# A change to a kernel

A Trainium2 kernel in raw Bass. Each change is traced through the code before it is run; then its result is given, and at the end why.

## The inputs

The reference program's inputs, by name, type and shape:

~~~text
L0_attn_hidden_states: float32 [4, 512, 512]
L0_attn_w_q_down: float32 [512, 192]
L0_attn_w_q_up_nope: float32 [192, 4096]
L0_attn_w_q_up_rope: float32 [192, 2048]
L0_attn_w_kv_down: float32 [512, 64]
L0_attn_w_k_rope: float32 [512, 64]
L0_attn_w_uk: float32 [4096, 64]
L0_attn_w_uv: float32 [4096, 64]
L0_attn_w_out: float32 [4096, 512]
L0_ffn_W_base: float32 [512, 512]
L0_ffn_b_base: float32 [512]
L0_ffn_lora_A: float32 [16, 8, 512]
L0_ffn_lora_B: float32 [16, 512, 8]
L0_ffn_router_W: float32 [16, 512]
L0_ffn_router_b: float32 [16]
L0_ffn_domain_prior: float32 [16]
L0_ffn_active: int32 [4]
~~~

## The kernel

This version passes the check below. Parts that the changes do not touch are left out, as marked.

~~~python
from contextlib import ExitStack
import numpy as np
import concourse.bass as bass
from concourse import mybir
F32 = mybir.dt.float32
F32R = mybir.dt.float32r
BF16 = mybir.dt.bfloat16
I32 = mybir.dt.int32
ALU = mybir.AluOpType
ACT = mybir.ActivationFunctionType
AX = mybir.AxisListType.X
P = 128
NB, S, D = 4, 512, 512
ST = S // P
KC = D // P
H = 32
QL, KVL, DN, DR, DV = 192, 64, 128, 64, 128
HD = KVL + DR
HALF = DR // 2
NE, R = 4, 8
NZ = NE * R
EPS_LN = 1e-5
EPS_PRIOR = 1e-12
LORA_SCALE = 16.0 / 8.0
SCORE_SCALE = float(np.float32(1.0) / np.sqrt(np.float32(DN + DR)))
MASKED = -1e30
HIGHEST = 3e38
PAIRS = H // 2
STEPS = 3 * ST
FIRST, DOWN = ST, 2 * ST
OH = D // 2
W0 = OH + NZ + NE
WB = W0 + OH
DC = QL + KVL + DR
UNITS = 5
BODY_PAIRS = 4
BODY = UNITS * BODY_PAIRS
BODIES = PAIRS // BODY_PAIRS
MEMBERS = (
    ((0, 3, 0),),
    ((1, 3, 0),),
    ((0, 2, 0), (0, 0, 384)),
    ((1, 2, 0), (1, 0, 384)),
    ((0, 1, 0), (1, 1, 256)),
)
RING = 4
T_LAG = 3
PV_SLOT = 3
HEAD_BLOCKS = 11
PT_BLOCKS = 2 * HEAD_BLOCKS
OUT_SLOT = {1: 0, 4: 1}
OUT_SLOT_TAIL = {1: 0, 2: 1}
TAIL = UNITS + 1
ACT_BANKS = (0, 2, 4)
ACT_COPIES = (1, 1, 2, 2, 3)
DVE_COPIES = (0, 1, 1, 2, 2)
_INS = ["L0_attn_hidden_states", "L0_attn_w_q_down", "L0_attn_w_q_up_nope", "L0_attn_w_q_up_rope",
        "L0_attn_w_kv_down", "L0_attn_w_k_rope", "L0_attn_w_uk", "L0_attn_w_uv", "L0_attn_w_out",
        "L0_ffn_W_base", "L0_ffn_b_base", "L0_ffn_lora_A", "L0_ffn_lora_B", "L0_ffn_router_W",
        "L0_ffn_router_b", "L0_ffn_domain_prior", "L0_ffn_active"]
def rope_tables():
    f = np.float32
    freqs = f(1.0) / f(10000.0) ** (np.arange(0, DR, 2, dtype=f) / f(DR))
    wavelengths = f(2.0 * np.pi) / freqs
    ramp = np.clip((wavelengths / f(4096.0) - f(1.0)) / f(32.0 - 1.0), f(0.0), f(1.0))
    inv_freq = freqs / (f(1.0) - ramp + ramp * f(40.0))
    angle = np.arange(S, dtype=f)[:, None] * inv_freq[None, :]
    cos = np.cos(angle).astype(f).reshape(ST, P, HALF).transpose(1, 0, 2)
    sin = np.sin(angle).astype(f).reshape(ST, P, HALF).transpose(1, 0, 2)
    return np.ascontiguousarray(cos), np.ascontiguousarray(np.stack([sin, -sin], axis=2))
def build(nc, hidden, w_q_down, w_q_up_nope, w_q_up_rope, w_kv_down, w_k_rope, w_uk, w_uv, w_out,
          W_base, b_base, lora_A, lora_B, router_W, router_b, domain_prior, active,
          rope_cos, rope_sin, out):
    with ExitStack() as ctx:
        def sem(name):
            return ctx.enter_context(nc.semaphore(name))
        sbuf_start = (nc.sbuf_base + 31) // 32 * 32
        sbuf_end = nc.sbuf_usable_end
        cursor = [sbuf_start]
        def place(name, shape, dt, at=None):
            size = int(np.prod(shape[1:])) * mybir.dt.size(dt)
            size = (size + 31) // 32 * 32
            where = cursor if at is None else at
            t = nc.alloc_sbuf_tensor_at(name, list(shape), dt, offset=where[0])
            where[0] += size
            assert where[0] <= sbuf_end, (name, where[0] - sbuf_end)
            return t
        wb_hi = place("wb_hi", [P, KC, WB], F32R)
        wb_lo = place("wb_lo", [P, KC, WB], F32R)
# ... lines 90 to 93 left out
        wq1_lo = place("wq1_lo", [P, H, HD], F32R)
        wq2 = place("wq2", [P, H, HD], F32R)
        x_sb = place("x_sb", [P, ST, D], F32)
        cq_hi = place("cq_hi", [P, 2, S], F32R)
        cq_lo = place("cq_lo", [P, 2, S], F32R)
        kT_hi = place("kT_hi", [P, S], F32R)
        kT_lo = place("kT_lo", [P, S], F32R)
        ckv = place("ckv", [P, ST, KVL], F32)
        cos_sb = place("cos_sb", [P, ST, HALF], F32)
        sin_sb = place("sin_sb", [P, ST, 2, HALF], F32)
        ident = place("ident", [P, P], F32)
        mask = place("mask", [P, S], F32)
        small = place("small", [P, 60], F32)
        def columns(at, n):
            return small[:, at:at + n]
        prior_row, three_halves = columns(9, 4), columns(0, 1)
        logit, neg_logit_max, logit_exp, logit_sum = columns(13, 4), columns(17, 1), columns(18, 4), columns(22, 1)
        inv_logit_sum, alpha = columns(23, 1), columns(24, 4)
        neg_max = columns(28, 2 * RING).rearrange("p (r m) -> p r m", m=2)
        row_sum = columns(36, 2 * RING).rearrange("p (r m) -> p r m", m=2)
        inv_sum = columns(44, 2 * RING).rearrange("p (r m) -> p r m", m=2)
        ones, eps, minus_half = columns(52, 2), columns(54, 1), columns(55, 1)
        wait_slots = small[0:1, 56:60]
        region_a = [cursor[0]]
        wo_hi = place("wo_hi", [P, PAIRS, D], F32R)
        wo_lo = place("wo_lo", [P, PAIRS, D], F32R)
        region_b0 = cursor[0]
        nope_a = place("nope_a", [P, H, DN], F32, region_a)
        nope_b = place("nope_b", [64, H, DN], F32, region_a)
        nopeT_a = [place(f"nopeT_a{i}", [P, 4, P], F32, region_a) for i in range(2)]
        nopeT_b = [place(f"nopeT_b{i}", [P, 4, 64], F32, region_a) for i in range(2)]
        uk_sb = place("uk_sb", [P, H, KVL], F32, region_a)
        rope_a = place("rope_a", [P, H, DR], F32, region_a)
        rope_bb = place("rope_bb", [P, H, DR], F32, region_a)
        assert region_a[0] <= region_b0
# ... lines 129 to 147 left out
        rb = [region_b0]
        prob = [place(f"prob{i}", [P, S], F32, rb) for i in range(RING)]
        probT = place("probT", [P, PT_BLOCKS, P], F32, rb)
        oT_hi = [place(f"oT_hi{i}", [P, S], F32R, rb) for i in range(3)]
# ... lines 152 to 167 left out
        Y = [ctx.enter_context(nc.psum_tensor(f"Y{i}", [P, 2, 512], F32)) for i in range(2)]
        XZ = [ctx.enter_context(nc.psum_tensor(f"XZ{i}", [P, 2, 512], F32)) for i in range(2)]
        X, Z = [xz[:, 0, :] for xz in XZ], [xz[:, 1, :] for xz in XZ]
# ... lines 171 to 175 left out
        def f32(t):
            return t.bitcast(F32)
# ... lines 178 to 194 left out
        GATHERED = 5 * NE + 1
        def loop(eng, start, end):
            return nc.Fori(start, end, engines=(eng.engine,), hint_back_edge=True)
        def rounds(eng, n, body):
            body(0)
            with loop(eng, 1, n) as i:
                body(i)
        def pipelined(eng, opening, body, between):
            opening()
            body(0)
            between()
            with loop(eng, 1, G4 // 2 - 1) as i:
                body(i)
            body(G4 // 2 - 1)
        def final(g):
            return isinstance(g, int) and g == G4 - 1
        def first(i):
            return isinstance(i, int) and i == 0
        with nc.Block() as block:
# ... lines 214 to 278 left out
                def rotary_hi():
                    act.wait_ge(rope_in, 48)
                    nc.scalar.activation(wq2[:, :, KVL:HD], rope_bb[:], ACT.Copy)
                    nc.scalar.activation(wq1_hi[:, :, KVL:HD], rope_a[:], ACT.Copy).then_inc(rope_hi_set, 1)
                def nopeTa_copy(g, j):
                    act.wait_ge(nopeT_ps, g + 1)
                    nc.scalar.activation(nopeT_a[j][:], nopeTa_ps[j].rearrange("p (h q) -> p h q", h=4),
                                         ACT.Copy).then_inc(nopeTa_set, 1)
# ... lines 287 to 319 left out
                def transpose_nope(g, j):
                    for h in range(4):
                        nc.tensor.transpose(nopeTa_ps[j][:, h * P:(h + 1) * P],
                                            nope_a[:, 4 * g + h, :], ident[:])
                    for h in range(4):
                        last = nc.tensor.transpose(nopeTb_ps[j][:, h * 64:(h + 1) * 64],
                                                   nope_b[:, 4 * g + h, :],
                                                   ident[0:64, 0:64])
                    last.then_inc(nopeT_ps, 1)
# ... lines 329 to 366 left out
            def _(dve):
# ... lines 368 to 374 left out
                def rotary_lo():
                    dve.wait_ge(rope_hi_set, 1)
                    nc.vector.tensor_tensor(wq2[64:P, :, KVL:HD], rope_bb[64:P, :, :], f32(wq2[64:P, :, KVL:HD]), ALU.subtract)
                def nopeTb_copy(g, j):
                    dve.wait_ge(nopeT_ps, g + 1)
                    nc.vector.tensor_copy(nopeT_b[j][:], nopeTb_ps[j][:, 0:256].rearrange("p (h q) -> p h q", h=4)
                                          ).then_inc(nopeTb_set, 1)
# ... lines 382 to 401 left out
                last.then_inc(up_filled, 1)
                nc.vector.tensor_scalar(prior_raw[:], prior_raw[:], EPS_PRIOR, None, ALU.add).then_inc(prior_eps, 1)
                for t in range(ST):
                    dve.wait_ge(x_in[t], 16)
# ... lines 406 to 434 left out
        y_ps, y_added = sem("y_ps"), sem("y_added")
        GROUPS_0, GROUPS = 1 + ST, 3 + ST
        def banks_of(s, opening=False):
            if opening:
                return (Y[1], XZ[1])[s % 2]
            if s >= DOWN:
                return (Y[0], XZ[1])[s % 2]
            return (XZ[1], Y[1], Y[0])[s % 3]
        def attention(b, slot_work, tail):
            for u in range(BODY):
                slot_work(0, u)
            with loop(b[1], 1, BODIES - 1) as g:
                for u in range(BODY):
                    slot_work(g, u)
            for u in range(BODY + tail):
                slot_work(BODIES - 1, u)
        def known(g, u, least):
            return not isinstance(g, int) or BODY * g + u >= least
        def within(g, u, most):
            return not isinstance(g, int) or BODY * g + u <= most
        def output_group(g, p):
            return (BODY_PAIRS // 2) * g + (p - 3 - (p + 1) % 2) // 2
        def output_rows(u):
            p, k = u // UNITS, u % UNITS
            slots = OUT_SLOT if u < BODY else OUT_SLOT_TAIL
            return 2 * ((p + 1) % 2) + slots[k] if k in slots else None
        def oT_buffer(q):
            return 2 if q % 2 else (q // 2) % 2
        def probT_unit(v):
            k = v % UNITS
            if k == UNITS - 1:
                return probT[:].rearrange("p (h s) q -> p h s q", h=2)[:, :, 2:6:3, :]
            at = HEAD_BLOCKS * (k % 2) + k // 2
            return probT[:, at:at + 10:3, :]
        def bank_unit(v):
            if v % UNITS == UNITS - 1:
                return probT_ps[v % 2].rearrange("p (h s q) -> p h s q", h=2, s=2)
            return probT_ps[v % 2].rearrange("p (s q) -> p s q", s=4)
        def copy_probT(eng, do, b, g, v):
            pair = 16 * b + BODY_PAIRS * g + v // UNITS
            eng.wait_ge(probT_done, 80 * b + BODY * g + v + 1)
            if known(g, v, UNITS):
                eng.wait_ge(pv_done, pair)
            if eng.engine == nc.scalar.engine:
                do.activation(probT_unit(v), bank_unit(v), ACT.Copy).then_inc(probT_by_act, 1)
            else:
                do.tensor_copy(probT_unit(v), bank_unit(v)).then_inc(probT_by_dve, 1)
        SLOTS = UNITS * PAIRS
        LAST_PAIR = PAIRS - 1
        with nc.Block() as block:
            @block.sync
            def _(sp):
                def sequence(b, last):
                    if not last:
                        sp.wait_ge(scores_ps, SLOTS * (b + 1))
                        for t in range(ST):
                            sp.dma_start(x_next[:, t, :], hidden[bass.ds(b + 1, 1), t * P:(t + 1) * P, :]
                                         .rearrange("a p d -> (a p) d")).then_inc(x_in[t], 16)
                    for t in range(ST):
                        sp.wait_ge(x_updated, 8 * b + 4 + t + 1)
                        sp.dma_start(out[bass.ds(b, 1), t * P:(t + 1) * P, :].rearrange("a p d -> (a p) d"),
                                     x_sb[:, t, :]).then_inc(x_out[t], 16)
                def load_out(i):
                    for j in range(2):
                        g = 2 * i + j
                        if not first(i):
                            sp.wait_ge(outw_ps, g - 1)
                        rows = bass.ds(g * (4 * DV), 4 * DV)
# ... lines 503 to 507 left out
                with loop(sp, 0, NB - 1) as b:
                    sequence(b, False)
                sequence(NB - 1, True)
                for t in range(ST):
                    sp.wait_ge(x_out[t], 16 * NB)
            @block.gpsimd
            def _(pool):
                def z_constants():
                    for i in range(2):
                        pad = ident[:, 0:2 * (63 - NZ)].rearrange("p (a z) -> p a z", a=2)
                        nc.gpsimd.tensor_tensor(za[i][:, :, NZ + 1:64], pad, pad, ALU.subtract)
                        nc.gpsimd.tensor_tensor(za[i][:, :, NZ], ones, ones, ALU.mult)
                        last = nc.gpsimd.tensor_tensor(zT_lo[i][:], ident[:], ident[:], ALU.subtract)
                    last.then_inc(z_static, 1)
                def rough_deviations(group, s, n):
                    pool.wait_ge(var_set, group + 1)
                    nc.gpsimd.tensor_tensor(var_eps[:, s:s + n], moments[:, s:s + n, 1],
                                            eps.broadcast_to([P, n]), ALU.add).then_inc(eps_added, 1)
                    pool.wait_ge(eps_added, group + 1)
                    nc.gpsimd.tensor_tensor(rough[:, s:s + n], var_eps[:, s:s + n],
                                            minus_half.broadcast_to([P, n]), ALU.pow).then_inc(rough_set, 1)
                def down_deviations(b, s):
                    d, at = 4 * (b + 1) + s - DOWN, slice(s, s + 1)
# ... lines 531 to 536 left out
                    pool.wait_ge(down_newton_set, 4 * d + 2)
                    nc.gpsimd.tensor_tensor(newton[:, at], newton[:, at], minus_half, ALU.mult).then_inc(down_newton_set, 1)
                    pool.wait_ge(down_newton_set, 4 * d + 3)
                    nc.gpsimd.tensor_tensor(newton[:, at], newton[:, at], three_halves, ALU.add).then_inc(down_newton_set, 1)
                    pool.wait_ge(down_newton_set, 4 * d + 4)
                    nc.gpsimd.tensor_tensor(rstd[:, at], newton[:, at], rough[:, at], ALU.mult).then_inc(down_rstd_set, 1)
                def halves(b, n, half):
                    m = 32 * b + 2 * n + half
                    pool.wait_ge(q_rot_set, m + 1)
                    rot = q_tok[:, :, :, KVL:HD].rearrange("p t h (k f) -> p (t h) k f", k=2)
                    nc.gpsimd.tensor_tensor(rot, rot, q_sin[:, :, ::-1, :], ALU.add).then_inc(q_tok_set, 1)
                def steps(b, start, end):
                    group = GROUPS_0 + GROUPS * b
                    if end > FIRST:
                        rough_deviations(group if start == 0 else 0, FIRST, ST)
                    if start == 0:
                        rough_deviations(group + (1 if end > FIRST else 0), 0, 2)
                        pool.wait_ge(y_ps, 32 * b + 29)
                    z_constants()
                    if start == 0:
                        rough_deviations(group + (2 if end > FIRST else 1), 2, 2)
                    if end > DOWN:
                        for t in range(ST):
                            down_deviations(b, DOWN + t)
                        for half in range(2):
                            halves(b + 1, 0, half)
                def attend(b):
                    def work(g, u):
                        if u % UNITS in (0, 2) and within(g, u, UNITS * LAST_PAIR - 1):
                            halves(b, BODY_PAIRS * g + u // UNITS + 1, (u % UNITS) // 2)
                        if within(g, u, SLOTS - 1):
                            n = 80 * b + BODY * g + u
                            pool.wait_ge(inv_sum_set, n + 1)
                            for m, (_, i, c) in enumerate(MEMBERS[u % UNITS]):
                                w = (i + 1) * P
                                last = nc.gpsimd.tensor_tensor(prob[u % RING][:, c:c + w], prob[u % RING][:, c:c + w],
                                                               inv_sum[:, u % RING, m:m + 1].broadcast_to([P, w]),
                                                               ALU.mult)
                            last.then_inc(prob_scaled, 1)
                    attention((b, pool), work, 0)
# ... lines 577 to 583 left out
            def _(pe):
                def transpose_x(b, s):
                    pe.wait_ge(xn_set, 12 * b + 8 + s + 1)
                    for c in range(KC):
                        last = nc.tensor.transpose(X[0][:, c * P:(c + 1) * P],
                                                   xn[s % 2][:, c * P:(c + 1) * P], ident[:])
                    last.then_inc(xT_ps, 1)
# ... lines 591 to 607 left out
                def ffn_products(b, s, half):
                    a, z = ((0, W0), (W0, WB))[half]
                    for c in range(KC):
                        for j, (xt, w) in enumerate(((xT_hi, wb_hi), (xT_hi, wb_lo), (xT_lo, wb_hi))):
                            last = nc.tensor.matmul(banks_of(s, first(b + 1))[:, half, 0:z - a], xt[s % 2][:, c, :], w[:, c, a:z],
                                                    start=(c == 0 and j == 0), stop=(c == KC - 1 and j == 2))
                    if half == 0:
                        last.then_inc(z_ps, 1)
                def down_products(b, s, half):
                    for c in (2 * half, 2 * half + 1):
                        for j, (xt, w) in enumerate(((xT_hi, wd_hi), (xT_hi, wd_lo), (xT_lo, wd_hi))):
                            last = nc.tensor.matmul(banks_of(s, first(b + 1))[:, 0, 0:DC], xt[s % 2][:, c, :], w[:, c, :],
                                                    start=(c == 0 and j == 0), stop=(c == KC - 1 and j == 2))
                    if half:
                        last.then_inc(down_ps, 1)
                def transpose_z(b, s):
                    pe.wait_ge(za_set, 8 * b + 4 + s + 1)
                    nc.tensor.transpose(Z[0][:, 0:P], za[s % 2][:].rearrange("p a z -> p (a z)"),
                                        ident[:]).then_inc(zT_ps, 1)
# ... lines 627 to 636 left out
                def transpose_down(b, s):
                    d = 4 * (b + 1) + s - DOWN
                    pe.wait_ge(down_set, d + 1)
                    pe.wait_ge(k_rot_set, d + 1)
                    for a in range(3):
                        last = nc.tensor.transpose(banks_of(s, first(b + 1))[:, 1, a * P:(a + 1) * P], down[s % 2][:, a, :], ident[:])
                    last.then_inc(ckT_ps, 1)
# ... lines 644 to 653 left out
                def steps(b, start, end):
                    transpose_x(b, start)
                    for s in range(start, end):
                        products = ffn_products if s < DOWN else down_products
                        wait_for_products(b, s, start)
                        products(b, s, 0)
                        if s > start:
                            (transpose_z if s <= DOWN else transpose_down)(b, s - 1)
                        if s + 1 < end:
                            transpose_x(b, s + 1)
                        if start == FIRST:
                            fold_output(s - FIRST)
                        products(b, s, 1)
                        if start < s <= DOWN:
                            lora(b, s - 1)
                    if end == FIRST:
                        transpose_z(b, end - 1)
                        lora(b, end - 1)
                    else:
                        pe.wait_ge(x_updated, 8 * b + 4 + DOWN)
                        if start == FIRST:
                            pe.wait_ge(ckT_hi, ST - 1)
                            pe.wait_ge(ckT_lo, ST - 1)
                        q_products(b + 1, 0, 0, True)
                        transpose_down(b, end - 1)
                        q_transposes(b + 1, 0, 0, True)
                        pe.wait_ge(ckT_hi, 4 * (b + 2))
                        pe.wait_ge(ckT_lo, 4 * (b + 2))
                        q_products(b + 1, 0, 1, False)
                        q_transposes(b + 1, 0, 1, False)
                def q_products(b, n, half, opening):
                    m = 32 * b + 2 * n + half
                    if not opening:
                        pe.wait_ge(q_lat_set, m)
                        pe.wait_ge(q_rot_set, m)
                    cols = [w[:, bass.ds(2 * n, 2), :].rearrange("p h r -> p (h r)") for w in (wq1_hi, wq1_lo, wq2)]
                    for tt in range(2):
                        rows = slice((2 * half + tt) * P, (2 * half + tt + 1) * P)
                        parts = ((cq_hi[:, 0, rows], cols[0]), (cq_hi[:, 0, rows], cols[1]), (cq_lo[:, 0, rows], cols[0]),
                                 (cq_hi[:, 1, rows], cols[2]), (cq_lo[:, 1, rows], cols[2]))
                        for j, (c, w) in enumerate(parts):
                            last = nc.tensor.matmul(q_ps[:, tt * 256:(tt + 1) * 256], c, w, start=(j == 0), stop=(j == 4))
                    last.then_inc(q_done, 1)
                def q_transposes(b, n, half, opening):
                    m = 32 * b + 2 * n + half
                    pe.wait_ge(q_tok_set, m + 1)
                    pe.wait_ge(q_lat_set, m + 1)
                    if not opening:
                        pe.wait_ge(qT_hi_set, m)
                        pe.wait_ge(qT_lo_set, m)
                    for h in range(2):
                        for tt in range(2):
                            last = nc.tensor.transpose(qT_ps[:, (2 * h + tt) * P:(2 * h + tt + 1) * P],
                                                       q_tok[:, tt, h, :], ident[:])
                    last.then_inc(qT_done, 1)
# ... lines 709 to 725 left out
                def bank_copies(b, g, v):
                    pair = 16 * b + BODY_PAIRS * g + v // UNITS
                    return 3 * pair + ACT_COPIES[v % UNITS], 2 * pair + DVE_COPIES[v % UNITS]
                def transpose_probs(b, g, v):
                    pe.wait_ge(prob_scaled, 80 * b + BODY * g + v + 1)
                    if known(g, v, 2):
                        by_act, by_dve = bank_copies(b, g, v - 2)
                        if (v - 2) % UNITS in ACT_BANKS:
                            pe.wait_ge(probT_by_act, by_act)
                        else:
                            pe.wait_ge(probT_by_dve, by_dve)
                    for h, i, c in MEMBERS[v % UNITS]:
                        for j in range(i + 1):
                            at = slice(c + j * P, c + (j + 1) * P)
                            last = nc.tensor.transpose(probT_ps[v % 2][:, at], prob[v % RING][:, at], ident[:])
                    last.then_inc(probT_done, 1)
                def pv(b, g, p):
                    pair = 16 * b + BODY_PAIRS * g + p
                    by_act, by_dve = bank_copies(b, g, UNITS * p + UNITS - 1)
                    pe.wait_ge(probT_by_act, by_act)
                    pe.wait_ge(probT_by_dve, by_dve)
                    if known(g, UNITS * p, UNITS):
                        pe.wait_ge(oT_hi_set, pair)
                        pe.wait_ge(oT_lo_set, pair)
                    runs = ((0, 0, 3, 0), (0, 10, 1, 3), (1, 3, 3, 0), (2, 6, 2, 0), (3, 9, 1, 0))
                    for j, at, n, column in runs:
                        for h in range(2):
                            last = nc.tensor.matmul(o_ps[64 * h:64 * h + 64, column * P:(column + n) * P], ckv[:, j, :],
                                                    probT[:, HEAD_BLOCKS * h + at:HEAD_BLOCKS * h + at + n, :]
                                                    .rearrange("p s q -> p (s q)"), start=(j == 0 and column == 0),
                                                    stop=(j == 3 or column == 3), tile_position=(0, 64 * h),
                                                    skip_group_check=True)
                    last.then_inc(pv_done, 1)
                def output(b, g, p, t):
                    two = output_group(g, p)
                    first_pair = 2 * output_group(0, p)
                    n = 32 * b + 4 * two + t
                    if t == 0:
                        pe.wait_ge(oT_hi_set, 16 * b + 2 * two + 2)
                        pe.wait_ge(oT_lo_set, 16 * b + 2 * two + 2)
                    if not (isinstance(two, int) and two == 0 and t == 0):
                        pe.wait_ge(y_added, n)
                    for k in range(2):
                        last = output_products(two, oT_buffer(first_pair + k), t, k, out_ps)
                    last.then_inc(y_ps, 1)
                def output_products(two, buffer, t, k, bank):
                    rows = slice((ST - 1 - t) * P, (ST - t) * P)
                    w_hi, w_lo = (w[:, bass.ds(2 * two + k, 1), :].rearrange("p a o -> p (a o)") for w in (wo_hi, wo_lo))
                    for j, (o, w) in enumerate(((oT_hi, w_hi), (oT_hi, w_lo), (oT_lo, w_hi))):
                        last = nc.tensor.matmul(bank, o[buffer][:, rows], w, start=(k == 0 and j == 0),
                                                stop=(k == 1 and j == 2))
                    return last
                def last_outputs(b):
                    two = PAIRS // 2 - 1
                    pe.wait_ge(y_added, 32 * b + 4 * two)
                    pe.wait_ge(oT_hi_set, 16 * b + PAIRS - 1)
                    pe.wait_ge(oT_lo_set, 16 * b + PAIRS - 1)
                    for t in range(ST - 1):
                        output_products(two, oT_buffer(PAIRS - 2), t, 0, last_out_ps[t])
                    pe.wait_ge(oT_hi_set, 16 * b + PAIRS)
                    pe.wait_ge(oT_lo_set, 16 * b + PAIRS)
                    for t in range(ST):
                        if t == ST - 1:
                            output_products(two, oT_buffer(PAIRS - 2), t, 0, last_out_ps[t])
                        output_products(two, oT_buffer(PAIRS - 1), t, 1, last_out_ps[t]).then_inc(y_ps, 1)
                def attend(b):
                    def work(g, u):
                        k, p = u % UNITS, u // UNITS
                        if within(g, u, SLOTS - 1):
                            scores(b, g, u)
                        queries = within(g, u, UNITS * LAST_PAIR - 1)
                        n = BODY_PAIRS * g + p + 1
                        if k in (0, 2) and queries:
                            q_products(b, n, k // 2, False)
                        if k == PV_SLOT and known(g, u, UNITS):
                            pv(b, g, p - 1)
                        if known(g, u, T_LAG) and within(g, u, SLOTS - 1 + T_LAG):
                            transpose_probs(b, g, u - T_LAG)
                        if k in (1, 3) and queries:
                            q_transposes(b, n, k // 2, False)
                        if output_rows(u) is not None and known(g, u, 3 * UNITS):
                            output(b, g, p, output_rows(u))
                    attention((b, pe), work, TAIL)
                    last_outputs(b)
                steps(-1, FIRST, STEPS)
                with loop(pe, 0, NB - 1) as b:
                    attend(b)
                    steps(b, 0, STEPS)
                attend(NB - 1)
                steps(NB - 1, 0, FIRST)
            @block.scalar
            def _(act):
                def xT_high(b, s):
                    act.wait_ge(xT_ps, 12 * b + 8 + s + 1)
                    nc.scalar.activation(xT_hi[s % 2][:].rearrange("p c q -> p (c q)"), X[0],
                                         ACT.Copy).then_inc(xT_hi_set, 1)
                def z_high(b, s):
                    act.wait_ge(zT_ps, 8 * b + 4 + s + 1)
                    nc.scalar.activation(zT_hi[s % 2][:], Z[0][:, 0:P], ACT.Copy).then_inc(zT_hi_set, 1)
                def gate_exponentials(b, s):
                    act.wait_ge(max_set, 8 * b + 4 + s + 1)
                    nc.scalar.activation(logit_exp, logit, ACT.Exp, bias=neg_logit_max, scale=1.0,
                                         accum_out=logit_sum).then_inc(logit_exp_set, 1)
                def down_copies(b, s):
                    t, d = s - DOWN, 4 * (b + 1) + s - DOWN
                    act.wait_ge(k_cos_set, d + 1)
                    flat, bank = down[s % 2][:].rearrange("p a r -> p (a r)"), banks_of(s, first(b + 1))[:, 0, :]
                    nc.scalar.activation(flat[:, 0:QL], bank[:, 0:QL], ACT.Copy)
                    nc.scalar.activation(flat[:, QL:2 * P + KVL], bank[:, P:QL + KVL], ACT.Copy)
                    nc.scalar.activation(ckv[:, t, :], bank[:, QL:QL + KVL], ACT.Copy).then_inc(down_set, 1)
                def ckT_high(b, s):
                    bank = banks_of(s, first(b + 1))[:, 1, :]
                    rows = slice((s - DOWN) * P, (s - DOWN + 1) * P)
                    act.wait_ge(ckT_ps, 4 * (b + 1) + s - DOWN + 1)
                    nc.scalar.activation(cq_hi[:, :, rows], bank[:, 0:2 * P].rearrange("p (a q) -> p a q", a=2), ACT.Copy)
                    nc.scalar.activation(kT_hi[:, rows], bank[:, 2 * P:3 * P], ACT.Copy,
                                         scale=SCORE_SCALE).then_inc(ckT_hi, 1)
                def output_hi(g):
                    act.wait_ge(outw_ps, g + 1)
                    nc.scalar.activation(wo_hi[:, 2 * g:2 * g + 2, :], Y[0][:], ACT.Copy).then_inc(outw_hi, 1)
                def steps(b, start, end):
                    xT_high(b, start)
                    for s in range(start, end):
                        if s > start:
                            (z_high if s <= DOWN else ckT_high)(b, s - 1)
                        if s < DOWN:
                            gate_exponentials(b, s)
                        if s + 1 < end:
                            xT_high(b, s + 1)
                        if start == FIRST:
                            output_hi(s - FIRST)
                        if s >= DOWN:
                            down_copies(b, s)
                    if end == FIRST:
                        z_high(b, end - 1)
                    else:
                        q_latent(b + 1, 0, 0)
                        ckT_high(b, end - 1)
                        qT_high(b + 1, 0, 0, 0)
                        q_latent(b + 1, 0, 1)
                        qT_high(b + 1, 0, 1, 0)
                def q_latent(b, n, half):
                    m = 32 * b + 2 * n + half
                    act.wait_ge(q_rot_set, m + 1)
                    if not (isinstance(n, int) and n == 0 and half == 0):
                        act.wait_ge(qT_done, m)
                    nc.scalar.activation(q_tok[:, :, :, 0:KVL].rearrange("p t h r -> p (t h) r"),
                                         q_ps.rearrange("p (a r) -> p a r", r=HD)[:, :, 0:KVL],
                                         ACT.Copy).then_inc(q_lat_set, 1)
                def qT_high(b, n, half, par):
                    act.wait_ge(qT_done, 32 * b + 2 * n + half + 1)
                    nc.scalar.activation(qT_hi[par][:, :, half * 256:(half + 1) * 256],
                                         qT_ps.rearrange("p (h q) -> p h q", h=2), ACT.Copy).then_inc(qT_hi_set, 1)
                def oT_high(b, g, p):
                    q = p - 2
                    act.wait_ge(pv_done, 16 * b + BODY_PAIRS * g + q + 1)
                    if q % 2 == 0 and known(g, UNITS * q, 4 * UNITS):
                        act.wait_ge(y_ps, 32 * b + ST * ((BODY_PAIRS // 2) * g + q // 2 - 1))
                    elif q % 2 == 1 and known(g, UNITS * q, 3 * UNITS):
                        act.wait_ge(y_ps, 32 * b + ST * ((BODY_PAIRS // 2) * g + q // 2))
                    nc.scalar.activation(oT_hi[oT_buffer(q)][:], o_ps, ACT.Copy).then_inc(oT_hi_set, 1)
                def attend(b):
                    def work(g, u):
                        k, p = u % UNITS, u // UNITS
                        n1 = BODY_PAIRS * g + p + 1
                        queries = within(g, u, UNITS * LAST_PAIR - 1)
                        if k == 0 and known(g, u, 2 * UNITS):
                            oT_high(b, g, p)
                        if k in (2, 4) and queries:
                            qT_high(b, n1, k // 2 - 1, (p + 1) % 2)
                        if k in (1, 3) and queries:
                            q_latent(b, n1, k // 2)
                        if within(g, u, SLOTS - 1):
                            n = 80 * b + BODY * g + u
                            act.wait_ge(neg_max_set, n + 1)
                            if known(g, u, RING):
                                act.wait_ge(probT_done, n - RING + 1)
                            for m, (_, i, c) in enumerate(MEMBERS[k]):
                                w = (i + 1) * P
                                last = nc.scalar.activation(prob[u % RING][:, c:c + w], score_ps[u % 2][:, c:c + w],
                                                            ACT.Exp, bias=neg_max[:, u % RING, m:m + 1], scale=-1.0,
                                                            accum_out=row_sum[:, u % RING, m:m + 1])
                            last.then_inc(prob_set, 1)
                        v = u - T_LAG
                        if known(g, u, T_LAG) and within(g, u, SLOTS - 1 + T_LAG) and v % UNITS in ACT_BANKS:
                            copy_probT(act, nc.scalar, b, g, v)
                    attention((b, act), work, TAIL)
                steps(-1, FIRST, STEPS)
                with loop(act, 0, NB - 1) as b:
                    attend(b)
                    steps(b, 0, STEPS)
                attend(NB - 1)
                steps(NB - 1, 0, FIRST)
            @block.vector
            def _(dve):
                def source(b, s):
                    return x_next if FIRST <= s < DOWN and not first(b + 1) else x_sb
                def row_stats(b, s, before=None):
                    if before is not None:
                        dve.wait_ge(stats_set, before)
                    if FIRST <= s < DOWN:
                        dve.wait_ge(x_in[s - FIRST], 16 * (b + 2))
                    nc.vector.bn_stats(stats[:, s % ST, :], source(b, s)[:, s % ST, :]).then_inc(stats_set, 1)
                def row_moments(s):
                    return nc.vector.bn_aggr(moments[:, s, :], stats[:, s % ST, :])
                def deviations(group, s, n, roughs):
                    at = slice(s, s + n)
# ... lines 933 to 941 left out
                def norm(b, s, start):
                    if s >= start + 2:
                        dve.wait_ge(xT_ps, 12 * b + 8 + s - 1)
                    nc.vector.tensor_scalar(xn[s % 2][:], source(b, s)[:, s % ST, :], moments[:, s, 0:1],
                                            rstd[:, s:s + 1], ALU.subtract, ALU.mult).then_inc(xn_set, 1)
                def xT_low(b, s, stats_count=None):
                    dve.wait_ge(xT_hi_set, 12 * b + 8 + s + 1)
                    if stats_count is not None:
                        dve.wait_ge(stats_set, stats_count)
                    nc.vector.tensor_tensor(xT_lo[s % 2][:].rearrange("p c q -> p (c q)"), X[0],
                                            f32(xT_hi[s % 2][:]).rearrange("p c q -> p (c q)"),
                                            ALU.subtract).then_inc(xT_lo_set, 1)
                def gate_logits(b, s):
                    f = 8 * b + 4 + s
                    dve.wait_ge(z_ps, f + 1)
                    nc.vector.tensor_tensor(logit, banks_of(s, first(b + 1))[:, 0, OH + NZ:W0], prior_row, ALU.add).then_inc(logit_set, 1)
                    dve.wait_ge(logit_set, f + 1)
                    nc.vector.reduce_max(neg_logit_max, logit, AX, negate=True).then_inc(max_set, 1)
# ... lines 960 to 977 left out
                def z_low(b, s):
                    dve.wait_ge(zT_hi_set, 8 * b + 4 + s + 1)
                    nc.vector.tensor_tensor(zT_lo[s % 2][0:64, :], Z[0][0:64, 0:P], f32(zT_hi[s % 2][0:64, :]),
                                            ALU.subtract).then_inc(zT_lo_set, 1)
                def update_rows(b, s):
                    if FIRST <= s and not first(b + 1):
                        dve.wait_ge(x_out[s - FIRST], 16 * (b + 1))
                    dve.wait_ge(y_done, 8 * b + 4 + s + 1)
                    old, new = (x[:, s % ST, :].rearrange("p (a o) -> p a o", a=2) for x in (source(b, s), x_sb))
                    nc.vector.scalar_tensor_tensor(out=new, in0=banks_of(s, first(b + 1))[:, :, 0:OH], scalar=0.5, in1=old,
                                                   op0=ALU.mult, op1=ALU.add).then_inc(x_updated, 1)
# ... lines 989 to 1009 left out
                def output_lo(g):
                    dve.wait_ge(outw_hi, g + 1)
                    nc.vector.tensor_tensor(wo_lo[:, 2 * g:2 * g + 2, :], Y[0][:], f32(wo_hi[:, 2 * g:2 * g + 2, :]),
                                            ALU.subtract).then_inc(outw_lo, 1)
                def steps(b, start, end):
# ... lines 1015 to 1068 left out
                    else:
# ... lines 1070 to 1073 left out
                        qT_low(b + 1, 0, 1, 0)
                def q_rotary(b, n, half):
                    m = 32 * b + 2 * n + half
                    dve.wait_ge(q_done, m + 1)
                    if not (isinstance(n, int) and n == 0 and half == 0):
                        dve.wait_ge(qT_done, m)
                    for tt in range(2):
                        t = 2 * half + tt
                        q = q_ps[:, tt * 256:(tt + 1) * 256].rearrange("p (h r) -> p h r", h=2)[:, :, KVL:HD] \
                            .rearrange("p h (k f) -> p h k f", k=2)
                        nc.vector.tensor_tensor(q_tok[:, tt, :, KVL:HD].rearrange("p h (k f) -> p h k f", k=2), q,
                                                cos_sb[:, t, :].unsqueeze(1).unsqueeze(1).broadcast_to([P, 2, 2, HALF]),
                                                ALU.mult)
                        last = nc.vector.tensor_tensor(q_sin[:, 2 * tt:2 * tt + 2, :, :], q,
                                                       sin_sb[:, t, :, :].unsqueeze(1).broadcast_to([P, 2, 2, HALF]),
                                                       ALU.mult)
                    last.then_inc(q_rot_set, 1)
                def qT_low(b, n, half, par):
                    dve.wait_ge(qT_hi_set, 32 * b + 2 * n + half + 1)
                    at = slice(half * 256, (half + 1) * 256)
                    nc.vector.tensor_tensor(qT_lo[par][:, :, at], qT_ps.rearrange("p (h q) -> p h q", h=2),
                                            f32(qT_hi[par][:, :, at]), ALU.subtract).then_inc(qT_lo_set, 1)
                def inverse_sums(b, g, v):
                    n = 80 * b + BODY * g + v
                    dve.wait_ge(prob_set, n + 1)
                    k = len(MEMBERS[v % UNITS])
                    nc.vector.reciprocal(inv_sum[:, v % RING, 0:k], row_sum[:, v % RING, 0:k]).then_inc(inv_sum_set, 1)
                def add_output(b, two, t, bank=out_ps):
                    dve.wait_ge(y_ps, 32 * b + 4 * two + t + 1)
                    nc.vector.tensor_tensor(x_sb[:, t, :], bank, x_sb[:, t, :], ALU.add).then_inc(y_added, 1)
                def last_outputs(b, more):
                    count = 12 * b + 8 + (ST if more else 0)
                    for t in range(ST):
                        if t in (1, 2):
                            dve.wait_ge(stats_set, count + t)
                        add_output(b, PAIRS // 2 - 1, t, last_out_ps[t])
                        if t in (1, 2):
                            done = row_moments(t - 1)
                            if t == 2:
                                done.then_inc(var_set, 1)
                        if t < 2:
                            dve.wait_ge(y_added, 32 * b + 29 + t)
                            row_stats(b, t)
                    deviations(1 + 3 * b, 0, 2, GROUPS_0 + GROUPS * b + (2 if more else 1))
                def next_stats(b):
                    count = 12 * b + 8
                    for s in range(FIRST, DOWN):
                        row_stats(b, s, count + s - FIRST if s > FIRST else None)
                        if s > FIRST:
                            row_moments(s - 1)
                    dve.wait_ge(stats_set, count + ST)
                def attend(b, more):
                    def work(g, u):
                        k, p = u % UNITS, u // UNITS
                        last_slot = first(BODIES - 1 - g) and u == BODY + TAIL - 1
                        if last_slot and more:
                            next_stats(b)
                        n1 = BODY_PAIRS * g + p + 1
                        queries = within(g, u, UNITS * LAST_PAIR - 1)
                        if within(g, u, SLOTS - 1):
                            dve.wait_ge(scores_ps, 80 * b + BODY * g + u + 1)
                            nc.vector.memset(wait_slots[:, u % RING:u % RING + 1], 0.0)
                            for m, (_, i, c) in enumerate(MEMBERS[k]):
                                w = (i + 1) * P
                                bank = score_ps[u % 2][:, c:c + w]
                                last = nc.vector.tensor_tensor_reduce(bank, bank, mask[:, S - w:S], -1.0, HIGHEST,
                                                                      ALU.add, ALU.min, neg_max[:, u % RING, m:m + 1])
                            last.then_inc(neg_max_set, 1)
                        if known(g, u, 1) and within(g, u, SLOTS):
                            inverse_sums(b, g, u - 1)
                        if k in (2, 4) and queries:
                            qT_low(b, n1, k // 2 - 1, (p + 1) % 2)
                        if k in (0, 2) and queries:
                            q_rotary(b, n1, k // 2)
                        if k == 0 and known(g, u, 2 * UNITS):
                            dve.wait_ge(oT_hi_set, 16 * b + BODY_PAIRS * g + p - 1)
                            nc.vector.tensor_tensor(oT_lo[oT_buffer(p - 2)][:], o_ps, f32(oT_hi[oT_buffer(p - 2)][:]),
                                                    ALU.subtract).then_inc(oT_lo_set, 1)
                        if last_slot and more:
                            row_moments(DOWN - 1).then_inc(var_set, 1)
                        v = u - T_LAG
                        if known(g, u, T_LAG) and within(g, u, SLOTS - 1 + T_LAG) and v % UNITS not in ACT_BANKS:
                            copy_probT(dve, nc.vector, b, g, v)
                        if output_rows(u) is not None and known(g, u, 3 * UNITS):
                            add_output(b, output_group(g, p), output_rows(u))
                    attention((b, dve), work, TAIL)
                dve.wait_ge(mask_set, 1)
                steps(-1, FIRST, STEPS)
                with loop(dve, 0, NB - 1) as b:
                    attend(b, True)
                    last_outputs(b, True)
                    steps(b, 0, STEPS)
                attend(NB - 1, False)
                last_outputs(NB - 1, False)
                steps(NB - 1, 0, FIRST)
def kernel(**inputs):
    import numpy as _np
    import concourse.bacc as _bacc
    from concourse import mybir as _mybir
    from concourse.bass_utils import run_bass_kernel_spmd as _run
    nc = _bacc.Bacc("TRN2", target_bir_lowering=False, num_devices=1, dynamic_dma_scratch_size=4096)
    arrays, args = {}, []
    for name in _INS:
        a = _np.ascontiguousarray(inputs[name])
        arrays[f"in_{name}_dram"] = a
        args.append(nc.dram_tensor(f"in_{name}_dram", a.shape, _mybir.dt.from_np(a.dtype), kind="ExternalInput").ap())
    for name, a in zip(("rope_cos", "rope_sin"), rope_tables()):
        arrays[f"in_{name}_dram"] = a
        args.append(nc.dram_tensor(f"in_{name}_dram", a.shape, F32, kind="ExternalInput").ap())
    args.append(nc.dram_tensor("out_0_dram", (NB, S, D), F32, kind="ExternalOutput").ap())
    build(nc, *args)
    r = _run(nc, [arrays], core_ids=[0])
    return r.results[0]["out_0_dram"]
~~~

## The check

Each version is built for the chip and then run in the instruction-level simulator with its race detector on. The run must end, and the outputs must be finite and agree with the reference within bounds. A version can fail by a data race, a semaphore race, a deadlock, NaN or inf, wrong values, a read of memory that it has not written, or a refusal by the build. The simulator fills memory that was never written with NaN and refuses most reads of bytes that still belong to an earlier tile.

## Change 1, to the kernel above

~~~diff
--- before.py
+++ after.py
@@ -43,13 +43,13 @@
     ((1, 2, 0), (1, 0, 384)),
     ((0, 1, 0), (1, 1, 256)),
 )
-RING = 4
-T_LAG = 3
-PV_SLOT = 3
+RING = 5
+T_LAGS = {0: (3,), 2: (4, 3), 4: (4, 3)}
+PV_SLOT, PV_SLOT_TAIL = 4, 3
 HEAD_BLOCKS = 11
 PT_BLOCKS = 2 * HEAD_BLOCKS
-OUT_SLOT = {1: 0, 4: 1}
-OUT_SLOT_TAIL = {1: 0, 2: 1}
+OUT_SLOT = {1: 0, 3: 1}
+OUT_SLOT_TAIL = {0: 0, 1: 1}
 TAIL = UNITS + 1
 ACT_BANKS = (0, 2, 4)
 ACT_COPIES = (1, 1, 2, 2, 3)
@@ -103,17 +103,17 @@
         sin_sb = place("sin_sb", [P, ST, 2, HALF], F32)
         ident = place("ident", [P, P], F32)
         mask = place("mask", [P, S], F32)
-        small = place("small", [P, 60], F32)
+        small = place("small", [P, 67], F32)
         def columns(at, n):
             return small[:, at:at + n]
         prior_row, three_halves = columns(9, 4), columns(0, 1)
         logit, neg_logit_max, logit_exp, logit_sum = columns(13, 4), columns(17, 1), columns(18, 4), columns(22, 1)
         inv_logit_sum, alpha = columns(23, 1), columns(24, 4)
         neg_max = columns(28, 2 * RING).rearrange("p (r m) -> p r m", m=2)
-        row_sum = columns(36, 2 * RING).rearrange("p (r m) -> p r m", m=2)
-        inv_sum = columns(44, 2 * RING).rearrange("p (r m) -> p r m", m=2)
-        ones, eps, minus_half = columns(52, 2), columns(54, 1), columns(55, 1)
-        wait_slots = small[0:1, 56:60]
+        row_sum = columns(38, 2 * RING).rearrange("p (r m) -> p r m", m=2)
+        inv_sum = columns(48, 2 * RING).rearrange("p (r m) -> p r m", m=2)
+        ones, eps, minus_half = columns(58, 2), columns(60, 1), columns(61, 1)
+        wait_slots = small[0:1, 62:67]
         region_a = [cursor[0]]
         wo_hi = place("wo_hi", [P, PAIRS, D], F32R)
         wo_lo = place("wo_lo", [P, PAIRS, D], F32R)
@@ -457,7 +457,10 @@
         def output_rows(u):
             p, k = u // UNITS, u % UNITS
             slots = OUT_SLOT if u < BODY else OUT_SLOT_TAIL
-            return 2 * ((p + 1) % 2) + slots[k] if k in slots else None
+            return 2 * ((p + 1) % 2) + slots[k] if k in slots and u < BODY + UNITS else None
+        def ready_units(g, u):
+            return [u - lag for lag in T_LAGS.get(u % UNITS, ())
+                    if known(g, u, lag) and within(g, u - lag, SLOTS - 1)]
         def oT_buffer(q):
             return 2 if q % 2 else (q // 2) % 2
         def probT_unit(v):
@@ -797,14 +800,14 @@
                         n = BODY_PAIRS * g + p + 1
                         if k in (0, 2) and queries:
                             q_products(b, n, k // 2, False)
-                        if k == PV_SLOT and known(g, u, UNITS):
-                            pv(b, g, p - 1)
-                        if known(g, u, T_LAG) and within(g, u, SLOTS - 1 + T_LAG):
-                            transpose_probs(b, g, u - T_LAG)
-                        if k in (1, 3) and queries:
-                            q_transposes(b, n, k // 2, False)
                         if output_rows(u) is not None and known(g, u, 3 * UNITS):
                             output(b, g, p, output_rows(u))
+                        if k == (PV_SLOT if u < BODY else PV_SLOT_TAIL) and known(g, u, UNITS):
+                            pv(b, g, p - 1)
+                        for v in ready_units(g, u):
+                            transpose_probs(b, g, v)
+                        if k in (2, 3) and queries:
+                            q_transposes(b, n, k - 2, False)
                     attention((b, pe), work, TAIL)
                     last_outputs(b)
                 steps(-1, FIRST, STEPS)
@@ -891,8 +894,8 @@
                         queries = within(g, u, UNITS * LAST_PAIR - 1)
                         if k == 0 and known(g, u, 2 * UNITS):
                             oT_high(b, g, p)
-                        if k in (2, 4) and queries:
-                            qT_high(b, n1, k // 2 - 1, (p + 1) % 2)
+                        if k in (3, 4) and queries:
+                            qT_high(b, n1, k - 3, (p + 1) % 2)
                         if k in (1, 3) and queries:
                             q_latent(b, n1, k // 2)
                         if within(g, u, SLOTS - 1):
@@ -906,9 +909,9 @@
                                                             ACT.Exp, bias=neg_max[:, u % RING, m:m + 1], scale=-1.0,
                                                             accum_out=row_sum[:, u % RING, m:m + 1])
                             last.then_inc(prob_set, 1)
-                        v = u - T_LAG
-                        if known(g, u, T_LAG) and within(g, u, SLOTS - 1 + T_LAG) and v % UNITS in ACT_BANKS:
-                            copy_probT(act, nc.scalar, b, g, v)
+                        for v in ready_units(g, u):
+                            if v % UNITS in ACT_BANKS:
+                                copy_probT(act, nc.scalar, b, g, v)
                     attention((b, act), work, TAIL)
                 steps(-1, FIRST, STEPS)
                 with loop(act, 0, NB - 1) as b:
@@ -1141,19 +1144,19 @@
                             last.then_inc(neg_max_set, 1)
                         if known(g, u, 1) and within(g, u, SLOTS):
                             inverse_sums(b, g, u - 1)
-                        if k in (2, 4) and queries:
-                            qT_low(b, n1, k // 2 - 1, (p + 1) % 2)
-                        if k in (0, 2) and queries:
-                            q_rotary(b, n1, k // 2)
+                        if k in (3, 4) and queries:
+                            qT_low(b, n1, k - 3, (p + 1) % 2)
                         if k == 0 and known(g, u, 2 * UNITS):
                             dve.wait_ge(oT_hi_set, 16 * b + BODY_PAIRS * g + p - 1)
                             nc.vector.tensor_tensor(oT_lo[oT_buffer(p - 2)][:], o_ps, f32(oT_hi[oT_buffer(p - 2)][:]),
                                                     ALU.subtract).then_inc(oT_lo_set, 1)
+                        if k in (0, 2) and queries:
+                            q_rotary(b, n1, k // 2)
                         if last_slot and more:
                             row_moments(DOWN - 1).then_inc(var_set, 1)
-                        v = u - T_LAG
-                        if known(g, u, T_LAG) and within(g, u, SLOTS - 1 + T_LAG) and v % UNITS not in ACT_BANKS:
-                            copy_probT(dve, nc.vector, b, g, v)
+                        for v in ready_units(g, u):
+                            if v % UNITS not in ACT_BANKS:
+                                copy_probT(dve, nc.vector, b, g, v)
                         if output_rows(u) is not None and known(g, u, 3 * UNITS):
                             add_output(b, output_group(g, p), output_rows(u))
                     attention((b, dve), work, TAIL)
@@ -1171,7 +1174,7 @@
     import concourse.bacc as _bacc
     from concourse import mybir as _mybir
     from concourse.bass_utils import run_bass_kernel_spmd as _run
-    nc = _bacc.Bacc("TRN2", target_bir_lowering=False, num_devices=1, dynamic_dma_scratch_size=4096)
+    nc = _bacc.Bacc("TRN2", target_bir_lowering=False, num_devices=1, dynamic_dma_scratch_size=2048)
     arrays, args = {}, []
     for name in _INS:
         a = _np.ascontiguousarray(inputs[name])
~~~

### Trace

1. The diff, hunk by hunk.
   - Constants: `RING` 4→5; `T_LAG` becomes `T_LAGS`; `PV_SLOT` 3→4 with tail 3; output slots become {1,3}, in the tail {0,1}.
   - `small` grows from 60 to 67 columns, with `row_sum`, `inv_sum`, `ones`, `eps`, `minus_half` and `wait_slots` moved.
   - `output_rows` is cut at `u < BODY + UNITS`; `ready_units` is new.
   - PE `work`: output moves before pv, probs are transposed in batches, `q_transposes` moves to k=2,3.
   - ACT: `qT_high` at k=3,4; copies follow `ready_units`.
   - DVE: `qT_low` at k=3,4; `q_rotary` goes after `oT_lo`; copies follow `ready_units`.
   - DMA scratch 4096→2048.

2. Columns. `neg_max` is 28..37, `row_sum` 38..47, `inv_sum` 48..57, `ones` 58..59, `eps` 60, `minus_half` 61, `wait_slots` 62..66. There is no overlap and the last index is 66 of 67. The constants are reached by name in the printed code; their writers are in left-out lines.

3. Space. `small` goes from 240 B (256 padded) to 268 B (288 padded): +32. One more `prob` is 512*4 = 2048 B. The scratch shrinks by 2048. Net growth is about 32 B if the scratch comes out of usable SBUF. The full total cannot be formed because placements are left out. No Pool DMA is printed in the second block.

4. Which units does `ready_units` give? At k=0, lag 3 gives unit 2 of the previous pair. At k=2, lags 4 and 3 give units 3 and 4 of the previous pair. At k=4 they give units 0 and 1 of the present pair. The order 0,1,2,3,4 is kept, each once. First trip: g=0, u=2 gives none, since `known(0,2,3)` is false; u=4 gives 0 and 1. Middle trip: u=2 gives v=-2 and -1, whose `% UNITS` is 3 and 4 and whose `% RING` is 3 and 4, consistent since 20 is a multiple of 5. Last: u=20 gives 17, u=22 gives 18 and 19, u=24 would give 20 and 21 but `within(g, u - lag, SLOTS - 1)` refuses 80 and 81.

5. Does a two-unit batch overrun the two `probT_ps` banks? Unit 0 waits for the copy of the previous unit 3 (DVE, slot k=2) and unit 1 for the copy of unit 4 (ACT, k=2). Unit 3 waits for unit 1's copy (DVE, k=4), unit 4 for unit 2's (ACT, k=0). All lie in earlier slots. ACT copies 0,2,4 and DVE 1,3 in order, so `ACT_COPIES` and `DVE_COPIES` still count correctly.

6. Could pv at k=4 deadlock with the copies? `pv(p-1)` needs 3*pair+3 ACT copies and 2*pair+2 DVE copies; the last are issued in slot k=2 of pair p. It needs `oT_hi_set` and `oT_lo_set` at least pair, produced at k=0 of pair p. The copy of unit 0 of pair p wants `pv_done` at least pair, which `pv(p-1)` gives, and PE issues pv before those transposes. At u=19 pv takes local pair 2; at u=23 the tail slot takes local pair 3, after units 18 and 19 at u=22. `oT_high` at u=25 finds it done.

7. Ring reuse. Exp at u writes `prob[u % 5]` after `probT_done >= n - 4`, so unit u-5 has been transposed. For k=0,1,2,3,4 that transpose sits in PE slot u-1, u-2, u-2, u-1, u-2. All are earlier, so no cycle. `row_sum` and `inv_sum` inherit the order: transpose u-5 waited on `prob_scaled`, which follows the reciprocal and Pool's read of `inv_sum`. `neg_max` of u-5 was read before `prob_set`, on which Pool's scaling and that transpose rest; the wait that orders DVE's rewrite sits in `scores`, left out, but the score bank is reused every two units, a shorter distance than the ring.

8. Query chain. Slot 0: `q_products` half 0, then `q_rotary`, then Pool `halves`; slot 1: `q_latent`. Slot 2 on PE: `q_products` half 1 waits `q_lat_set` and `q_rot_set` of half 0, then after the prob transposes `q_transposes` half 0 waits `q_tok_set` m+1. DVE slot 2 `q_rotary` half 1 waits `qT_done` m, the end of PE slot 2. Does PE slot 2 need anything from DVE after that? Its prob transposes need copies of 1 and 2, both earlier, and scaled unit 4 of the previous pair, whose reciprocal DVE issues in slot 0. No cycle.

9. Slot 3: ACT runs `qT_high` half 0, then `q_latent` half 1, which waits `q_rot_set` from DVE slot 2. PE slot 3 `q_transposes` half 1 waits `qT_hi_set` and `qT_lo_set` for half 0; DVE's `qT_low` in slot 3 waits only for scores of that slot, a reciprocal of unit 2 and `qT_hi_set`. `qT_ps` is therefore read by both before rewriting. Slot 4 drains half 1. The exact counts in `scores` are left out; the qT writes of pair p+1 still finish in slot 4 of pair p.

10. Outputs. At p=3, k=1 gives t=0 and k=3 gives t=1; p=4 gives t=2,3. `oT_hi` of pair p-2 lands at k=0, before the k=1 wait. DVE's `add_output` matches each slot. Tail: u=20 and 21 give t=2,3 of group 6; u=25 (k=0) would give a stray output, but `u < BODY + UNITS` cuts it. `oT_high` at u=25 waits `y_ps` 28 for buffer 2, which u=20 and 21 satisfy. `last_outputs` waits `y_added` 28.

11. Does the shift of `probT` and `oT` by 2048 B break an alias? Placements in the left-out lines cannot be read. Pool's `z_constants` waits `y_ps, 32 * b + 29`, after pv and all transposes, so `prob` and `probT` bytes are dead there; `oT` moves away from the base. No printed line gives a conflict.

12. The engines and operands of the moved instructions are unchanged: ACT and DVE read PSUM, Pool touches only SBUF. The Trainium skill's PSUM page calls for separating engines by bank and quadrant; the waits of steps 5, 8 and 9 do that.

13. No fault is found. The riskiest new access is exp writing `prob[u % RING]` under the batched transposes, closed by `act.wait_ge(probT_done, n - RING + 1)`; next is the unformed space total. The forecast is that the version passes.

Verdict before the run: it passes the check (chance of passing: 83 in 100).

### Result

The version passed the check. It also gave the right result on a Trainium2 chip.

## Why change 1 passed

A near version failed with a data race:

~~~text
PsumBankConflict: PSUM bank conflict (core 0): DVE READ(Y0) and the earlier PE WRITE(Y0) both use PSUM bank 1, partitions 0-31, and nothing orders them: the earlier instruction is PE instruction #1954 and engine DVE is only synchronized with PE instructions through #1942.
Prior Instruction I-4263 :  PE Matmult out=[dt.float32@Y0_set+512:[[1024, 128], [1, 512]]] in=[dt.float32r@wo_hi_68_set+7680:[[8192, 128], [1, 512]], dt.float32r@oT_lo2_114_set+384:[[512, 128], [1, 128]]] start_tensor_calc=False stop_tensor_calc=True tile_size=(128, 128) tile_position=(0, 0)  update:S[y_ps]++1
[cut]
~~~

From that version to this one:

~~~diff
--- before.py
+++ after.py
@@ -458,5 +458,5 @@
             p, k = u // UNITS, u % UNITS
             slots = OUT_SLOT if u < BODY else OUT_SLOT_TAIL
-            return 2 * ((p + 1) % 2) + slots[k] if k in slots else None
+            return 2 * ((p + 1) % 2) + slots[k] if k in slots and u < BODY + UNITS else None
         def ready_units(g, u):
             return [u - lag for lag in T_LAGS.get(u % UNITS, ())
@@ -784,10 +784,10 @@
                     pe.wait_ge(oT_hi_set, 16 * b + PAIRS - 1)
                     pe.wait_ge(oT_lo_set, 16 * b + PAIRS - 1)
-                    for t in (1, 2):
+                    for t in range(ST - 1):
                         output_products(two, oT_buffer(PAIRS - 2), t, 0, last_out_ps[t])
                     pe.wait_ge(oT_hi_set, 16 * b + PAIRS)
                     pe.wait_ge(oT_lo_set, 16 * b + PAIRS)
                     for t in range(ST):
-                        if t in (0, ST - 1):
+                        if t == ST - 1:
                             output_products(two, oT_buffer(PAIRS - 2), t, 0, last_out_ps[t])
                         output_products(two, oT_buffer(PAIRS - 1), t, 1, last_out_ps[t]).then_inc(y_ps, 1)
~~~

The easiest place to break is the tail. `TAIL = UNITS + 1` runs the last body to u=25, where k=0. The old `OUT_SLOT_TAIL = {1: 0, 2: 1}` had no slot 0, which kept u=25 empty. The new `{0: 0, 1: 1}` has one.

At u=25, p=5, `output_rows` would give t=0 and `output_group(3, 5)` gives 7: the group that `last_outputs` computes. `u < BODY + UNITS` means u < 25, so u=20 and 21 still give t=2 and 3 of group 6 and u=25 gives nothing.

The near version lacked that bound. Its output at u=25 raised `y_ps` to 32b+29, and `last_outputs` then wrote t=0 again. The DVE wait for 32b+29 could be met by the stray increment. The message's write is the last matmul of a t=0 output of group 7: `wo_hi` offset 7680 is pair 15, `oT_lo2` offset 384 is t=0. The stray output reads the same operands, so it is the count that points to the second write: after the stray output, the near loop over `(1, 2)` issues 6 matmuls and t=0 another 6, and 1954 − 1942 = 12. The reading instruction is cut; likely it is `add_output` for t=0.

The deciding rule, from the message and the PSUM page, is that two engines on one bank and quadrant must be ordered. A `y_ps` count orders them only if each increment belongs to one output. The loop hunk without the bound was not run.

The trace in hindsight. The forecast was right. Step 10 decided it: it found that u=25 "would give a stray output, but `u < BODY + UNITS` cuts it", exactly the near version's fault. The recount agrees on the columns in step 2, the batches in step 4, the transpose slots in step 7 and the `y_ps` and `y_added` values of 28 in step 10. Steps 7 and 9 leaned on `scores`, which is left out, and steps 3 and 11 on unprinted placements. The pass settles these for the build and the simulator; the correct chip run is a separate result.

To carry over. When a slot table of an unrolled tail gains a key, run every tail index through it: one extra index can repeat an output and let its semaphore count release the reader of a later write.
